# A change to a kernel

A Trainium2 kernel in Tile for eight cores. Each change is traced through the code before it is run; then its result is given, and at the end why.

## The kernel

This version passes the check below.

~~~python
import concourse.bass as bass
from concourse import mybir
from concourse.libnrt import PhysicalAddress, get_dma_mask_from_physical, logical_to_physical_core_id
BF = mybir.dt.bfloat16
F32 = mybir.dt.float32
F16 = mybir.dt.float16
I32 = mybir.dt.int32
ACT = mybir.ActivationFunctionType
OP = mybir.AluOpType
AX = mybir.AxisListType
EPS = 1e-5
LCOL = 256 + 257
def input_shard_spec():
    return {}
def _peer(arm, dst_rank):
    lg = arm.logical
    return logical_to_physical_core_id(lg - lg % 8 + dst_rank, 0, trn_type="TRN2")
def _masks(arm, ranks, n=4):
    taken = 0
    res = []
    for rk in ranks:
        pd = _peer(arm, rk)
        free = get_dma_mask_from_physical(arm.pa.phys, pd) & ~taken
        m = [e for e in range(16) if free >> e & 1][:n]
        assert len(m) == n, (rk, m)
        mask = sum(1 << e for e in m)
        taken |= mask
        res.append((mask, PhysicalAddress.from_phys(pd)))
    return res
def kernel(tc, ins, outs):
    nc = tc.nc
    with tc.sbuf_pool(name="cst", bufs=1) as cst, \
            tc.sbuf_pool(name="wk", bufs=4) as wk, \
            tc.sbuf_pool(name="pp", bufs=4) as ppool, \
            tc.psum_pool(name="ps", bufs=4) as psw, \
            tc.psum_pool(name="po", bufs=1) as pso:
        _body(tc, nc, ins, outs[0], cst, wk, ppool, psw, pso)
def _merge(items):
    import heapq
    q = []
    for n, (start, gen) in enumerate(items):
        heapq.heappush(q, (start, n, gen))
    while q:
        t, n, gen = heapq.heappop(q)
        try:
            d = next(gen)
        except StopIteration:
            continue
        heapq.heappush(q, (t + (1.0 if d is None else d), n, gen))
def _drain(gen):
    for _ in gen:
        pass
def _body(tc, nc, ins, out, cst, wk, ppool, psw, pso):
    x = ins["L0_attn_x"]
    V, S, G, T = nc.vector, nc.scalar, nc.gpsimd, nc.tensor
    D = nc.sync
    def ct(shape, dt, name):
        return cst.tile(shape, dt, name=name)
    sched = tc.manual_schedule(engines={mybir.EngineType.Pool, mybir.EngineType.DVE, mybir.EngineType.PE, mybir.EngineType.Activation})
    sched.__enter__()
    warm = ct([1, 1], F32, "warm")
    V.memset(warm[:], 0.0)
    S.activation(warm[:], warm[:], ACT.Tanh)
    pid = nc.partition_id()
    b = (pid >> 2).with_bounds(min_val=0, max_val=1)
    r = (pid & 3).with_bounds(min_val=0, max_val=3)
    xsb = ct([128, 8, 256], BF, "xsb")
    xv = x[:, :, :].rearrange("b (j r p) d -> p b j r d", r=4, p=128)
    hx = ct([16, 256], BF, "hx")
    xc = x[:, :, :].rearrange("b (c q) d -> (b c) q d", q=512)
    def load_x(lo, hi):
        D.dma_start(out=xsb[:, lo:hi, :], in_=xv[:, bass.ds(b, 1), lo:hi, bass.ds(r, 1), :])
    kmb = ct([128, 3, 2], BF, "kmb")
    w1 = ct([128, 2, 640], BF, "w1")
    wo2b = ct([65, 9], BF, "wo2b")
    bo1b = ct([64, 1], BF, "bo1b")
    w2 = ct([128, 5, 256], BF, "w2")
    b1b = ct([128, 5], BF, "b1b")
    b2b = ct([9, 256], BF, "b2b")
    gb = ct([128, 2, 256], BF, "gb")
    bob = ct([128, 256], BF, "bob")
    wq = ct([128, 2, 256], BF, "wq")
    wkx = ct([128, 2, 257], BF, "wkx")
    bqb = ct([128, 2], BF, "bqb")
    wv = ct([128, 2, 256], BF, "wv")
    wo = ct([128, 2, 256], BF, "wo")
    bvb = ct([128, 2], BF, "bvb")
    A = nc.scalar
    W1 = ins["L0_ffn_W1"]
    W2 = ins["L0_ffn_W2"]
    B1i = ins["L0_ffn_b1"]
    bc = lambda t: t.rearrange("(o d) -> o d", o=1).broadcast_to([128, 256])
    A.dma_start(out=kmb[:], in_=ins["L0_ffn_mix_kernel"].rearrange("t (h f) -> f t h", h=2))
    load_x(0, 2)
    A.dma_start(out=w1[:, :, 512:576], in_=ins["L0_ffn_Wo1"].rearrange("(h f) m -> f h m", h=2))
    A.dma_start(out=w1[:, :, 576:640], in_=W1[8].rearrange("(h f) m -> f h m", h=2))
    for h in range(2):
        A.dma_start(out=w1[:, h, 0:512].rearrange("f (p m) -> f p m", p=8), in_=W1[0:8, h * 128:(h + 1) * 128, :].rearrange("p f m -> f p m"))
    ql = ((r * 128 + 511) & 511).with_bounds(min_val=0, max_val=511)
    qr = ((r * 128 + 128) & 511).with_bounds(min_val=0, max_val=511)
    c0 = b * 8
    cl = (c0 + ((r + 3) >> 2)).with_bounds(min_val=0, max_val=9)
    cr = (c0 + ((r + 1) >> 2)).with_bounds(min_val=0, max_val=9)
    D.dma_start(out=hx[1:8, :], in_=xc[bass.ds(cl, 7), bass.ds(ql, 1), :])
    D.dma_start(out=hx[0:1, :], in_=xc[bass.ds(c0, 1), bass.ds(ql, 1), :])
    D.dma_start(out=hx[8:15, :], in_=xc[bass.ds(cr, 7), bass.ds(qr, 1), :])
    D.dma_start(out=hx[15:16, :], in_=xc[bass.ds(c0 + 7, 1), bass.ds(qr, 1), :])
    load_x(2, 8)
    D.dma_start(out=bo1b[:], in_=ins["L0_ffn_bo1"].rearrange("(m o) -> m o", o=1))
    D.dma_start(out=wo2b[0:64, :], in_=ins["L0_ffn_Wo2"][:, :])
    D.dma_start(out=wo2b[64:65, :], in_=ins["L0_ffn_bo2"].rearrange("(o p) -> o p", o=1))
    D.dma_start(out=w2[:, 0:4, :], in_=W2[0:8].rearrange("(c t) m d -> (t m) c d", t=2))
    D.dma_start(out=w2[64:128, 4, :], in_=W2[8])
    D.dma_start(out=b1b[0:64, 0:4], in_=B1i[0:8].rearrange("(c t) m -> t m c", t=2)[0])
    D.dma_start(out=b1b[64:128, 0:4], in_=B1i[0:8].rearrange("(c t) m -> t m c", t=2)[1])
    D.dma_start(out=b1b[64:128, 4:5], in_=B1i[8:9].rearrange("p m -> m p"))
    D.dma_start(out=b2b[:], in_=ins["L0_ffn_b2"][:, :])
    D.dma_start(out=gb[:, 0, :], in_=bc(ins["L0_ffn_gamma"]))
    D.dma_start(out=gb[:, 1, :], in_=bc(ins["L0_ffn_beta"]))
    D.dma_start(out=wo[:], in_=ins["L0_attn_Wo"].rearrange("(h k) e -> k h e", h=2))
    D.dma_start(out=wv[:], in_=ins["L0_attn_Wv"].rearrange("(h k) e -> k h e", h=2))
    D.dma_start(out=bvb[:], in_=ins["L0_attn_bv"].rearrange("(h k) -> k h", h=2))
    D.dma_start(out=bob[:], in_=bc(ins["L0_attn_bo"]))
    D.dma_start(out=wq[:], in_=ins["L0_attn_Wq"].rearrange("(h k) e -> k h e", h=2))
    D.dma_start(out=wkx[:, :, 0:256], in_=ins["L0_attn_Wk"].rearrange("(h k) e -> k h e", h=2))
    D.dma_start(out=wkx[:, :, 256:257], in_=ins["L0_attn_bk"].rearrange("(h k o) -> k h o", h=2, o=1))
    D.dma_start(out=bqb[:], in_=ins["L0_attn_bq"].rearrange("(h k) -> k h", h=2))
    onb = ct([128, 128], BF, "onb")
    V.memset(onb[:], 1.0)
    idb = ct([128, 128], BF, "idb")
    idh = ct([128, 128], F16, "idh")
    G.affine_select(out=idb[:], in_=onb[:], pattern=[[-1, 128]], compare_op=OP.is_equal, fill=0.0, base=0, channel_multiplier=1)
    mhalf = ct([128, 8], F32, "mhalf")
    V.memset(mhalf[:], -0.5)
    vt = ct([16, 4], F32, "vt")
    V.memset(vt[:], 1.0)
    G.affine_select(out=vt[:], in_=vt[:], pattern=[[100, 4]], compare_op=OP.not_equal, fill=0.0, base=0, channel_multiplier=1)
    G.affine_select(out=vt[:], in_=vt[:], pattern=[[100, 4]], compare_op=OP.not_equal, fill=0.0, base=-315, channel_multiplier=1)
    ramp = ct([128, 9], F32, "ramp")
    for p in range(9):
        V.memset(ramp[:, p:p + 1], 9.0 - p)
    t32 = [ct([128, 128], F32, f"t32{i}") for i in range(4)]
    hkb = [ct([128, 640], BF, f"hkb{i}") for i in range(4)]
    for i in range(4):
        G.memset(t32[i][64:128, :], 1.0)
        V.memset(hkb[i][:, 512:576], 0.0)
    V.tensor_copy(idh[:], idb[:])
    valid = ct([16, 1], F32, "valid")
    kmf = ct([128, 6], F32, "kmf")
    dg = ct([128, 6, 128], BF, "dg")
    wo2 = ct([128, 9], F32, "wo2")
    bo1 = ct([64, 1], F32, "bo1")
    gh = ct([128, 256], BF, "gh")
    bh = ct([128, 256], F32, "bh")
    xT = ct([128, 2, 8, 130], F16, "xT")
    xT2 = ct([128, 2, 8, 130], F16, "xT2")
    hL = ct([128, 9, 2], F16, "hL")
    hR = ct([128, 9, 2], F16, "hR")
    edge = [ct([128, 2, 2], F16, f"edge{g}") for g in range(8)]
    x1 = ct([128, 8, 256], F32, "x1")
    x2 = ct([128, 8, 256], F32, "x2")
    rla = ct([128, 8], F32, "rla")
    rall = ct([128, 8, 8], F32, "rall")
    stair = ct([128, 896], BF, "stair")
    msk = ct([128, 4, 128], BF, "msk")
    eall = ct([128, 8, 32], F16, "eall")
    mine = [ct([128, LCOL], BF, f"mine{i}") for i in range(8)]
    every = [ct([128, 4, LCOL], BF, f"every{i}") for i in range(8)]
    qT = [ct([128, 2, 128], BF, f"qT{i}") for i in range(8)]
    osb = [ct([128, 256], BF, f"osb{i}") for i in range(8)]
    orx = [ct([128, 8, 256], BF, f"orx{i}") for i in range(8)]
    orx2 = [nc.dram_tensor(f"orx2_{i}", [128, 8, 256], BF) for i in range(8)]
    crowR = ct([128, 256], BF, "crowR")
    V.memset(hL[:], 0.0)
    V.memset(hR[:], 0.0)
    V.memset(wo2[:], 0.0)
    V.memset(w2[0:64, 4, :], 0.0)
    V.memset(crowR[:], 0.0)
    for g in range(8):
        V.memset(mine[g][:, 512:513], 1.0)
    B1 = ct([128, 45], BF, "B1")
    V.memset(B1[:], 0.0)
    onf = ct([128, 128], F32, "onf")
    nob = ct([128, 128], BF, "nob")
    V.memset(onf[:], 1.0)
    V.memset(nob[:], -1.0)
    V.tensor_copy(kmf[:], kmb[:].rearrange("f t h -> f (t h)"))
    for i in range(6):
        V.tensor_scalar(dg[:, i, :], idb[:], kmf[:, i:i + 1], None, op0=OP.mult)
    def consts2b():
        V.tensor_copy(bo1[:], bo1b[:])
        V.tensor_copy(wo2[0:65, :], wo2b[:])
        yield
    def consts3():
        G.affine_select(out=stair[:].rearrange("p (a c) -> p a c", c=128), in_=onb[:].unsqueeze(1).broadcast_to([128, 7, 128]), pattern=[[128, 7], [1, 128]], compare_op=OP.is_ge, fill=0.0, base=-384, channel_multiplier=-1)
        for kt in range(4):
            yield 2.0
            G.tensor_copy(msk[:, kt, :], stair[:, bass.ds((r + (3 - kt)) * 128, 128)])
    def pt(shape, dt=F32, name="w"):
        return psw.tile(shape, dt, name=name, tag="w", bufs=3)
    def ln_stats(srcs, parts, name, plus=0.0, after=0.75):
        n = len(srcs)
        mv = wk.tile([128, n, 2], F32, name=name + "mv", tag="mv", bufs=16)
        for i, s in enumerate(srcs):
            st = wk.tile([128, 6], F32, name=name + "st", tag="st", bufs=16)
            V.bn_stats(st[:parts], s)
            V.bn_aggr(mv[:parts, i, :], st[:parts])
        rs = wk.tile([128, n], F32, name=name + "rs", tag="rs", bufs=16)
        V.tensor_scalar(rs[:parts], mv[:parts, :, 1], EPS, None, op0=OP.add)
        yield 0.25 + 0.4 * n
        G.tensor_tensor(rs[:parts], rs[:parts], mhalf[:parts, :n], op=OP.pow)
        if plus is None:
            return rs, mv
        yield 0.55 + 0.16 * n
        nb = wk.tile([128, n], F32, name=name + "nb", tag="nb", bufs=16)
        V.scalar_tensor_tensor(nb[:parts], mv[:parts, :, 0], -1.0, rs[:parts], op0=OP.mult, op1=OP.mult)
        if plus:
            V.tensor_scalar(nb[:parts], nb[:parts], plus, None, op0=OP.add)
        return rs, nb
    def halo1():
        rs, nb = yield from ln_stats([hx[:]], 16, "h")
        xlh = wk.tile([16, 256], F16, name="xlh", tag="xlh", bufs=1)
        V.tensor_copy(valid[:], vt[:, bass.ds(r, 1)])
        V.tensor_scalar(nb[:16], nb[:16], valid[:], None, op0=OP.mult)
        V.tensor_scalar(rs[:16], rs[:16], valid[:], None, op0=OP.mult)
        V.tensor_scalar(xlh[:], hx[:], rs[:16, 0:1], nb[:16, 0:1], op0=OP.mult, op1=OP.add)
        yield 0.6
        ph = pt([128, 2, 16], F16, "ph")
        for h in range(2):
            T.transpose(ph[:, h, :], xlh[:, h * 128:(h + 1) * 128], idh[:16, :16])
        yield 0.3
        V.tensor_copy(xT[:, :, :, 0], ph[:, :, 0:8])
        V.tensor_copy(xT[:, :, :, 129], ph[:, :, 8:16])
    xlns = {}
    def ffn_a(js, src, which):
        rs, nb = yield from ln_stats([src(j) for j in js], 128, f"a{which}")
        yield 0.25
        for i, j in enumerate(js):
            xln = wk.tile([128, 256], F16, name="xln", tag=f"xln{min(which, 2)}", bufs=8)
            G.tensor_scalar(xln[:], src(j), rs[:, i:i + 1], nb[:, i:i + 1], op0=OP.mult, op1=OP.add)
            xlns[which, j] = xln
            yield 0.55
    def ffn_t(j, xTt, which):
        xln = xlns[which, j]
        p = pt([128, 2, 128], F16, "ptr")
        for h in range(2):
            T.transpose(p[:, h, :], xln[:, h * 128:(h + 1) * 128], idh[:])
        yield 0.35
        if which >= 2:
            V.tensor_copy(edge[j][:].rearrange("p e h -> p h e"), p[:, :, 0:128:127])
        S.copy(xTt[:, :, j, 1:129], p[:])
    def ffn_b(j, xTt, which, src, dst):
        par = j % 4
        xln = xlns[which, j]
        pm = pt([128, 2, 128], F32, "pm")
        for h in range(2):
            for t in range(3):
                T.matmul(pm[:, h, :], lhsT=dg[:, t * 2 + h, :], rhs=xTt[:, h, j, t:t + 128], start=t == 0, stop=t == 2)
        yield 0.65
        xm = wk.tile([128, 2, 128], F16, name="xm", tag="xm")
        S.copy(xm[:], pm[:])
        yield 0.5
        pz = pt([128, 128], F32, "pz")
        for h in range(2):
            T.matmul(pz[:], lhsT=w1[:, h, 512:640], rhs=xm[:, h, :], start=h == 0, stop=h == 1)
        yield 0.4
        S.activation(t32[par][0:64, :], pz[0:64, :], ACT.Tanh, bias=bo1[:])
        yield 0.5
        hb = psw.tile([128, 128], F32, name="hb", tag="hb", bufs=1)
        sc = hb[:, 0:9]
        T.matmul(sc, lhsT=t32[par][:], rhs=wo2[:], start=True, stop=True)
        p8 = hb[:, 16:80]
        for h in range(2):
            T.matmul(p8, lhsT=xm[:, h, :], rhs=w1[:, h, 576:640], start=h == 0, stop=h == 1)
        hp = psw.tile([128, 512], F32, name="hp", tag="s", bufs=2)
        for h in range(2):
            T.matmul(hp[:], lhsT=xm[:, h, :], rhs=w1[:, h, 0:512], start=h == 0, stop=h == 1)
        yield 0.35
        mx = wk.tile([128, 2], F32, name="mx", tag="mx")
        eq = wk.tile([128, 9], F32, name="eq", tag="eq")
        V.tensor_reduce(mx[:, 0:1], sc, axis=AX.X, op=OP.max)
        V.scalar_tensor_tensor(eq[:], sc, mx[:, 0:1], ramp[:], op0=OP.is_equal, op1=OP.mult)
        V.tensor_reduce(mx[:, 1:2], eq[:], axis=AX.X, op=OP.max)
        hk = hkb[par]
        V.tensor_scalar(hk[:, 512:521], eq[:], mx[:, 1:2], None, op0=OP.is_equal)
        yield 0.9
        V.tensor_tensor(hk[:, 0:512].rearrange("p (c m) -> p c m", c=8), hp[:].rearrange("p (c m) -> p c m", c=8),
                        hk[:, 512:520].unsqueeze(2).broadcast_to([128, 8, 64]), op=OP.mult)
        V.tensor_tensor(hk[:, 576:640], p8, hk[:, 520:521].broadcast_to([128, 64]), op=OP.mult)
        yield 0.9
        hm = wk.tile([128, 5, 128], BF, name="hm", tag="hm")
        pk = pt([128, 5, 128], BF, "pk")
        for c in range(5):
            T.transpose(pk[:, c, :], hk[:, c * 128:(c + 1) * 128], idb[:])
        yield 0.5
        S.copy(hm[:], pk[:])
        xb = wk.tile([128, 256], F32, name="xb", tag="xb")
        G.tensor_tensor(xb[:], src, bh[:], op=OP.add)
        yield 0.8
        pc = psw.tile([128, 256], F32, name="pc", tag="pc", bufs=1)
        T.matmul(pc[:], lhsT=idh[:], rhs=xln[:], start=True, stop=False)
        for c in range(5):
            T.matmul(pc[:], lhsT=hm[:, c, :], rhs=w2[:, c, :], start=False, stop=c == 4)
        yield 1.0
        rs, mv = yield from ln_stats([pc[:]], 128, f"b{which}", None)
        t2 = wk.tile([128, 256], F32, name="t2", tag="t2")
        V.scalar_tensor_tensor(t2[:], pc[:], mv[:, 0, 0:1], gh[:], op0=OP.subtract, op1=OP.mult)
        yield 0.9
        V.scalar_tensor_tensor(dst, t2[:], rs[:, 0:1], xb[:], op0=OP.mult, op1=OP.add)
    Aw = ct([128, 2, 256], BF, "Aw")
    wvo = ct([128, 2, 256], BF, "wvo")
    cq = ct([128, 2], F32, "cq")
    cst_row = ct([128, 256], F32, "crow")
    def fold0():
        bsm = ct([9, 256], F32, "bsm")
        V.tensor_copy(B1[0:64, 0:44:11], b1b[0:64, 0:4])
        V.tensor_copy(B1[64:128, 1:45:11], b1b[64:128, 0:4])
        V.tensor_copy(B1[64:128, 44:45], b1b[64:128, 4:5])
        V.tensor_copy(bsm[:], b2b[:])
        yield 0.6
        pb = pt([9, 256], F32, "pb")
        for c in range(5):
            T.matmul(pb[:], lhsT=B1[:, c * 9:(c + 1) * 9], rhs=w2[:, c, :], start=c == 0, stop=c == 4)
        yield 1.0
        V.tensor_tensor(w2[0:9, 4, :], pb[:], bsm[:], op=OP.add)
    def fold0b():
        V.tensor_scalar(bh[:], gb[:, 1, :], 0.5, None, op0=OP.mult)
        V.tensor_scalar(gh[:], gb[:, 0, :], 0.5, None, op0=OP.mult)
        yield
    woT = ct([128, 2, 256], BF, "woT")
    def fold1():
        pw = pt([128, 2, 2, 128], BF, "pw")
        for v in range(2):
            for d in range(2):
                T.transpose(pw[:, v, d, :], wo[:, d, v * 128:(v + 1) * 128], idb[:])
        yield 0.5
        S.copy(woT[:], pw[:].rearrange("p v d c -> p v (d c)"))
        yield 0.7
        pv = pt([128, 2, 256], F32, "pv")
        for e in range(2):
            for v in range(2):
                T.matmul(pv[:, e, :], lhsT=wv[:, v, e * 128:(e + 1) * 128], rhs=woT[:, v, :], start=v == 0, stop=v == 1)
        yield 0.9
        S.copy(wvo[:], pv[:])
        yield 0.7
        pr = pt([128, 256], F32, "pr")
        for v in range(2):
            T.matmul(pr[:], lhsT=bvb[:, v:v + 1].broadcast_to([128, 128]), rhs=woT[:, v, :], start=v == 0, stop=False)
        for e in range(2):
            T.matmul(pr[:], lhsT=nob[:], rhs=wvo[:, e, :], start=False, stop=e == 1)
        yield 0.9
        V.tensor_tensor(cst_row[:], pr[:], bob[:], op=OP.add)
        hi = ct([128, 256], BF, "hi")
        V.tensor_copy(hi[:], cst_row[:])
        V.tensor_copy(crowR[0:1, :], hi[0:1, :])
        V.tensor_tensor(crowR[32:33, :], cst_row[32:33, :], hi[32:33, :], op=OP.subtract)
    def fold2():
        sA = ct([128, 2], F32, "sA")
        rk = ct([128, 2], F32, "rk")
        gk = ct([128, 2], F32, "gk")
        for e in range(2):
            pa = pt([128, 257], F32, "pa")
            for k in range(2):
                T.matmul(pa[:], lhsT=wq[:, k, e * 128:(e + 1) * 128], rhs=wkx[:, k, :], start=k == 0, stop=k == 1)
            yield 0.6
            V.tensor_reduce(sA[:, e:e + 1], pa[:, 0:256], axis=AX.X, op=OP.add)
            V.tensor_tensor(sA[:, e:e + 1], pa[:, 256:257], sA[:, e:e + 1], op=OP.subtract)
            V.tensor_scalar(sA[:, e:e + 1], sA[:, e:e + 1], 1.0 / 256, None, op0=OP.mult)
            V.tensor_scalar(Aw[:, e, :], pa[:, 0:256], sA[:, e:e + 1], 1.0 / 16, op0=OP.add, op1=OP.mult)
            yield 0.6
        V.tensor_reduce(rk[:], wkx[:, :, 0:256], axis=AX.X, op=OP.add)
        V.tensor_tensor(rk[:], wkx[:, :, 256], rk[:], op=OP.subtract)
        V.tensor_tensor(gk[:], rk[:], bqb[:], op=OP.mult)
        yield 1.2
        pq = pt([128, 8], F32, "pq")
        for k in range(2):
            T.matmul(pq[:, 0:1], lhsT=onf[:], rhs=gk[:, k:k + 1], start=k == 0, stop=k == 1)
        for d in range(2):
            for k in range(2):
                T.matmul(pq[:, 1 + d:2 + d], lhsT=wkx[:, k, d * 128:(d + 1) * 128], rhs=bqb[:, k:k + 1], start=k == 0, stop=k == 1)
            for k in range(2):
                T.matmul(pq[:, 3 + d:4 + d], lhsT=Aw[:, k, d * 128:(d + 1) * 128], rhs=onb[:, 0:1], start=k == 0, stop=k == 1)
        yield 0.6
        g0 = ct([128, 1], F32, "g0")
        V.tensor_scalar(g0[:], pq[:, 0:1], 1.0 / 256, None, op0=OP.mult)
        V.tensor_scalar(cq[:], pq[:, 1:3], g0[:], 1.0 / 16, op0=OP.add, op1=OP.mult)
        V.tensor_tensor(cq[:], cq[:], pq[:, 3:5], op=OP.subtract)
    def kslice(kt, h):
        return every[kt // 4][:, kt % 4, h * 128:(h + 1) * 128]
    def vslice(kt):
        return every[kt // 4][:, kt % 4, 256:513]
    ov = out[:, :, :].rearrange("b (j r p) d -> b p r j d", r=4, p=128)
    with tc.collective(replica_groups=[list(range(8))],
                       shared_outs=[hL[:], hR[:], rall[:], eall[:]] + [e[:] for e in every] + [o[:] for o in orx + orx2], sems=27) as cc:
        kvsem, edsem, osem = cc.sems[0:8], cc.sems[8:16], cc.sems[16:24]
        fsem, e2sem, o2sem = cc.sems[24], cc.sems[25], cc.sems[26]
        def proj(j):
            rs, nb = yield from ln_stats([x1[:, j, :]], 128, "p", 1.0)
            yield 0.35
            y = wk.tile([128, 256], BF, name="y", tag="y")
            G.tensor_scalar(y[:], x1[:, j, :], rs[:, 0:1], nb[:, 0:1], op0=OP.mult, op1=OP.add)
            yield 0.75
            p = pt([128, 2, 128], BF, "pty")
            for h in range(2):
                T.transpose(p[:, h, :], y[:, h * 128:(h + 1) * 128], idb[:])
            m = mine[j]
            yT = m[:, 0:256].rearrange("p (h t) -> p h t", h=2)
            yield 0.35
            S.copy(m[:, 0:256], p[:].rearrange("p h t -> p (h t)"))
            yield 0.5
            pv = pt([128, 256], F32, "pvv")
            T.matmul(pv[:], lhsT=onb[:], rhs=crowR[:], start=True, stop=False)
            for e in range(2):
                T.matmul(pv[:], lhsT=yT[:, e, :], rhs=wvo[:, e, :], start=False, stop=e == 1)
            pq = pt([128, 2, 128], F32, "pqq")
            for d in range(2):
                for e in range(2):
                    T.matmul(pq[:, d, :], lhsT=Aw[:, e, d * 128:(d + 1) * 128], rhs=yT[:, e, :], start=e == 0, stop=e == 1)
            yield 0.55
            S.copy(m[:, 256:512], pv[:])
            for d in range(2):
                S.activation(qT[j][:, d, :], pq[:, d, :], ACT.Identity, bias=cq[:, d:d + 1])
            yield 0.6
            for arm in tc.SwitchCoreId([mybir.EngineType.Pool], n=128):
                rank = arm.logical % 8
                base = rank - rank % 4
                tr = []
                for mask, pa in _masks(arm, [base + i for i in range(4)]):
                    tr.append(bass.RemoteDMATransfer(dma_engine_mask=mask, srcs=[m[:]], dsts=[bass.Dst(every[j][:, rank % 4, :], rid=pa.rid, pnc=pa.pnc, write_sem=kvsem[j].sem)], alu_op=bass.HOSTGEN_ALU_COPY))
                cc.remote_dma_fused(tr)
        n_soft = [0]
        Os = {}
        def unit(j, u, first, last):
            if first:
                cc.wait_inc(kvsem[j], 16, acquire=[every[j][:]], expected_ns=4000)
                Os[j] = pso.tile([128, 257], F32, name="O", tag="O")
            O = Os[j]
            s = psw.tile([128, 512], F32, name="s", tag="s", bufs=2)
            for n in range(4):
                for h in range(2):
                    T.matmul(s[:, n * 128:(n + 1) * 128], lhsT=kslice(4 * u + n, h), rhs=qT[j][:, h, :], start=h == 0, stop=h == 1)
            yield 0.65
            a = ppool.tile([128, 512], F32, name="a", tag="a")
            n_soft[0] += 1
            if n_soft[0] % 4 == 3:
                S.activation(a[:], s[:], ACT.Abs)
            else:
                V.tensor_scalar(a[:].bitcast(I32), s[:].bitcast(I32), 0x7FFFFFFF, None, op0=OP.bitwise_and)
            yield 0.75
            P = ppool.tile([128, 512], BF, name="P", tag="P")
            S.activation(P[:], a[:], ACT.Exp)
            yield 0.6
            if u == j:
                V.tensor_tensor(P[:], P[:], msk[:].rearrange("p k q -> p (k q)"), op=OP.mult)
                yield 0.45
            for n in range(4):
                T.matmul(O[:], lhsT=P[:, n * 128:(n + 1) * 128], rhs=vslice(4 * u + n), start=first and n == 0, stop=last and n == 3)
            if last:
                yield 0.7
                yield from attn_end(j, O)
        def attn_end(j, O):
            V.reciprocal(rla[:, j:j + 1], O[:, 256:257])
            V.scalar_tensor_tensor(x2[:, j, :], O[:, 0:256], rla[:, j:j + 1], x1[:, j, :], op0=OP.mult, op1=OP.add)
            yield 0.5
            yield from ffn_a([j], lambda j: x2[:, j, :], 2)
            yield from ffn_t(j, xT2, 2)
            yield 0.4
            for arm in tc.SwitchCoreId([mybir.EngineType.Pool], n=128):
                rank = arm.logical % 8
                base, rr = rank - rank % 4, rank % 4
                (mr, par_), (ml, pal) = _masks(arm, [base + (rr + 1) % 4, base + (rr + 3) % 4])
                lo = j + (1 if rr == 3 else 0)
                ro = j + (0 if rr == 0 else 1)
                cc.remote_dma_fused([
                    bass.RemoteDMATransfer(dma_engine_mask=mr, srcs=[edge[j][:, 1]], dsts=[bass.Dst(hL[:, lo, :], rid=par_.rid, pnc=par_.pnc, write_sem=edsem[j].sem)], alu_op=bass.HOSTGEN_ALU_COPY),
                    bass.RemoteDMATransfer(dma_engine_mask=ml, srcs=[edge[j][:, 0]], dsts=[bass.Dst(hR[:, ro, :], rid=pal.rid, pnc=pal.pnc, write_sem=edsem[j].sem)], alu_op=bass.HOSTGEN_ALU_COPY)])
        def ffn1a(js):
            yield from ffn_a(js, lambda j: xsb[:, j, :], 1)
        def ffn1(j):
            yield from ffn_t(j, xT, 1)
            yield 0.5
            yield from ffn_b(j, xT, 1, xsb[:, j, :], x1[:, j, :])
            yield 0.6
            yield from proj(j)
        def store(j, rx):
            for bb in range(2):
                D.dma_start(out=ov[bb, :, :, j, :], in_=rx[:, 4 * bb:4 * bb + 4, :])
        waited = set()
        def ffn2(j):
            for k in (j, j + 1):
                if k < 8 and k not in waited:
                    waited.add(k)
                    cc.wait_inc(edsem[k], 8, acquire=[hL[:, k:k + 2], hR[:, k:k + 2]], expected_ns=3000)
            V.tensor_copy(xT2[:, :, j, 0], hL[:, j, :])
            V.tensor_copy(xT2[:, :, j, 129], hR[:, j + 1, :])
            yield 0.3
            yield from ffn_b(j, xT2, 2, x2[:, j, :], osb[j][:])
            yield 0.6
            cc.remote_dma_broadcast_einops(orx[j][:], osb[j][:], remote_sem=osem[j], repeat="R p f -> S p R f")
            yield 3.0
            cc.wait_inc(osem[j], 16, acquire=[orx[j][:]])
            store(j, orx[j])
        def flags():
            cc.remote_dma_broadcast_einops(rall[:], rla[:], remote_sem=fsem, repeat="R p f -> S p R f")
            yield
        T1 = [TF1 + DF1 * j for j in range(8)]
        plan = [(4.3, ffn1a([0, 1])), (5.9, halo1()), (7.6, consts2b()), (7.8, ffn1a([2, 3])), (8.4, ffn1a([4, 5, 6, 7])),
                (12.0, fold0()), (12.8, fold0b()), (14.3, fold1()), (16.2, fold2()), (17.5, consts3())]
        plan += [(T1[j], ffn1(j)) for j in range(8)]
        for j in range(8):
            order = list(range(j + 1)) if j < 4 else [j] + list(range(j))
            plan += [(AT[j] + AP[j] * i, unit(j, u, i == 0, i == j)) for i, u in enumerate(order)]
        plan += [(F2T[j], ffn2(j)) for j in range(8)]
        plan += [(AT[7] + 8 * AP[7] + 5.0, flags())]
        _merge(plan)
        sched.__exit__(None, None, None)
        cc.wait_inc(fsem, 16, acquire=[rall[:]])
        ok = ct([128, 64], F32, "ok")
        okm = ct([128, 1], BF, "okm")
        V.tensor_scalar(ok[:], rall[:].rearrange("p r j -> p (r j)"), 1e-30, None, op0=OP.is_gt)
        V.tensor_reduce(okm[:], ok[:], axis=AX.X, op=OP.min)
        pf = pt([1, 1], F32, "pf")
        T.matmul(pf[:], lhsT=okm[:], rhs=onb[:, 0:1], start=True, stop=True)
        fl = ct([1, 1], I32, "fl")
        V.tensor_copy(fl[:], pf[:])
        fv = nc.values_load(fl[0:1, 0:1], min_val=0, max_val=128)
        with tc.If(fv < THRESH):
            slow(tc, nc, V, S, G, T, ct, psw, pt, wk, ppool, pso, kslice, vslice, qT, msk, idb, x1, x2)
            for j in range(8):
                _drain(ffn_a([j], lambda j: x2[:, j, :], 3))
                _drain(ffn_t(j, xT2, 3))
            ed2 = ct([128, 2, 8, 2], F16, "ed2")
            V.tensor_copy(ed2[:, 0].rearrange("p s h -> p h s"), xT2[:, :, :, 1])
            V.tensor_copy(ed2[:, 1].rearrange("p s h -> p h s"), xT2[:, :, :, 128])
            cc.remote_dma_broadcast_einops(eall[:], ed2[:].rearrange("p e s h -> p (e s h)"), remote_sem=e2sem, repeat="R p f -> S p R f")
            cc.wait_inc(e2sem, 16, acquire=[eall[:]])
            ev = eall[:].rearrange("p r (e s h) -> p r e s h", e=2, s=8)
            for e, off in ((1, 3), (0, 1)):
                pd = ct([128, 10, 2], F16, f"pad{e}")
                V.memset(pd[:], 0.0)
                nb = (b * 4 + ((r + off) & 3)).with_bounds(min_val=0, max_val=7)
                V.tensor_copy(pd[:, 1:9, :], ev[:, bass.ds(nb, 1), e, :, :].rearrange("p r s h -> p (r s) h"))
                st = ((r + 3) >> 2).with_bounds(min_val=0, max_val=1) if e else (1 + ((r + 1) >> 2)).with_bounds(min_val=1, max_val=2)
                V.tensor_copy(xT2[:, :, :, 0 if e else 129], pd[:, bass.ds(st, 8), :].rearrange("p s h -> p h s"))
            for j in range(8):
                _drain(ffn_b(j, xT2, 3, x2[:, j, :], osb[j][:]))
                cc.remote_dma_broadcast_einops(orx2[j][:], osb[j][:], remote_sem=o2sem, repeat="R p f -> S p R f")
            cc.wait_inc(o2sem, 128, acquire=[o[:] for o in orx2])
            for j in range(8):
                store(j, orx2[j])
THRESH = 128
TF1, DF1 = 7.6, 3.6
AT = [26.5, 30.0, 33.5, 37.0, 41.6, 47.2, 54.0, 62.5]
AP = [1.1, 1.1, 1.1, 1.12, 1.12, 1.12, 1.2, 1.4]
F2T = [57.0, 61.0, 65.0, 69.0, 72.5, 75.5, 80.5, 83.0]
def slow(tc, nc, V, S, G, T, ct, psw, pt, wk, ppool, pso, kslice, vslice, qT, msk, idb, x1, x2):
    mq = ct([128, 4, 128], BF, "mq")
    p = pt([128, 4, 128], BF, "pmq")
    for kt in range(4):
        T.transpose(p[:, kt, :], msk[:, kt, :], idb[:])
    V.tensor_copy(mq[:], p[:])
    def scores(j, u):
        s = pt([128, 512], F32, "s")
        for n in range(4):
            for h in range(2):
                T.matmul(s[:, n * 128:(n + 1) * 128], lhsT=qT[j][:, h, :], rhs=kslice(4 * u + n, h), start=h == 0, stop=h == 1)
        a = ppool.tile([128, 512], F32, name="a", tag="a")
        V.tensor_scalar(a[:].bitcast(I32), s[:].bitcast(I32), 0x7FFFFFFF, None, op0=OP.bitwise_and)
        if u == j:
            V.tensor_tensor(a[:], a[:], mq[:].rearrange("p k q -> p (k q)"), op=OP.mult)
        return a
    for j in range(8):
        nm = wk.tile([128, 9], F32, name="nm", tag="nm")
        for u in range(j + 1):
            a = scores(j, u)
            V.tensor_reduce(nm[:, u:u + 1], a[:], axis=AX.X, op=OP.max)
        V.tensor_reduce(nm[:, 8:9], nm[:, 0:j + 1], axis=AX.X, op=OP.max)
        V.tensor_scalar(nm[:, 8:9], nm[:, 8:9], -1.0, None, op0=OP.mult)
        O = pso.tile([128, 257], F32, name="O", tag="O")
        for u in range(j + 1):
            a = scores(j, u)
            P = ppool.tile([128, 512], BF, name="P", tag="P")
            S.activation(P[:], a[:], ACT.Exp, bias=nm[:, 8:9])
            if u == j:
                V.tensor_tensor(P[:], P[:], mq[:].rearrange("p k q -> p (k q)"), op=OP.mult)
            pp = pt([128, 4, 128], BF, "pp")
            for n in range(4):
                T.transpose(pp[:, n, :], P[:, n * 128:(n + 1) * 128], idb[:])
            PT = ppool.tile([128, 4, 128], BF, name="PT", tag="PT", bufs=2)
            V.tensor_copy(PT[:], pp[:])
            for n in range(4):
                T.matmul(O[:], lhsT=PT[:, n, :], rhs=vslice(4 * u + n), start=u == 0 and n == 0, stop=u == j and n == 3)
        rl = wk.tile([128, 1], F32, name="rl", tag="rl")
        V.reciprocal(rl[:], O[:, 256:257])
        V.scalar_tensor_tensor(x2[:, j, :], O[:, 0:256], rl[:], x1[:, j, :], op0=OP.mult, op1=OP.add)
~~~

## The check

Each version is built for the chip and then run in the instruction-level simulator with its race detector on. The run must end, and the outputs must be finite and agree with the reference within bounds. A version can fail by a data race, a semaphore race, a deadlock, NaN or inf, wrong values, a read of memory that it has not written, or a refusal by the build. The simulator fills memory that was never written with NaN and refuses most reads of bytes that still belong to an earlier tile. Tile gives a tile its slot at its first write; tiles of one tag take their slots in the order in which the code first writes them, while other ready work may be reordered; a deadlock over slots is found when the kernel is built. The race detector takes semaphore waits and drains, with what follows from them, as order. Queue order serves between TensorE's matmuls and transposes, except in the row-tile case below; on another engine it does not order a compute instruction's write after an earlier compute instruction's read, whatever the distance. It also counts as data races, when nothing orders them, two engines on one PSUM bank and 32-partition quadrant, reads included; two matmuls from different row tiles of one tiling mode into one bank and quadrant; and two Pool instructions in which different Q7 cores both read or both write the same 16 partitions, the cores being counted from each operand's start partition. A wait on an engine's compute instruction covers its earlier compute instructions. Most reads of SBUF or PSUM bytes last written under another tensor's name are refused, padding included.

## Change 1, to the kernel above

~~~diff
--- before.py
+++ after.py
@@ -39,14 +39,21 @@
     import heapq
     q = []
     for n, (start, gen) in enumerate(items):
-        heapq.heappush(q, (start, n, gen))
+        heapq.heappush(q, (start, n, gen, None))
     while q:
-        t, n, gen = heapq.heappop(q)
+        t, n, gen, cond = heapq.heappop(q)
+        if cond is not None and not cond():
+            assert t < 1000
+            heapq.heappush(q, (t + 0.1, n, gen, cond))
+            continue
         try:
             d = next(gen)
         except StopIteration:
             continue
-        heapq.heappush(q, (t + (1.0 if d is None else d), n, gen))
+        if callable(d):
+            heapq.heappush(q, (t, n, gen, d))
+        else:
+            heapq.heappush(q, (t + (1.0 if d is None else d), n, gen, None))
 def _drain(gen):
     for _ in gen:
         pass
@@ -56,10 +63,14 @@
     D = nc.sync
     def ct(shape, dt, name):
         return cst.tile(shape, dt, name=name)
-    sched = tc.manual_schedule(engines={mybir.EngineType.Pool, mybir.EngineType.DVE, mybir.EngineType.PE, mybir.EngineType.Activation})
+    sched = tc.manual_schedule(engines={mybir.EngineType.Pool, mybir.EngineType.DVE, mybir.EngineType.PE, mybir.EngineType.Activation, mybir.EngineType.SP})
     sched.__enter__()
     warm = ct([1, 1], F32, "warm")
     V.memset(warm[:], 0.0)
+    hL = ct([128, 9, 2], F16, "hL")
+    hR = ct([128, 9, 2], F16, "hR")
+    V.memset(hL[:], 0.0)
+    V.memset(hR[:], 0.0)
     S.activation(warm[:], warm[:], ACT.Tanh)
     pid = nc.partition_id()
     b = (pid >> 2).with_bounds(min_val=0, max_val=1)
@@ -76,7 +87,7 @@
     bo1b = ct([64, 1], BF, "bo1b")
     w2 = ct([128, 5, 256], BF, "w2")
     b1b = ct([128, 5], BF, "b1b")
-    b2b = ct([9, 256], BF, "b2b")
+    b2b = ct([73, 256], BF, "b2b")
     gb = ct([128, 2, 256], BF, "gb")
     bob = ct([128, 256], BF, "bob")
     wq = ct([128, 2, 256], BF, "wq")
@@ -109,12 +120,11 @@
     D.dma_start(out=bo1b[:], in_=ins["L0_ffn_bo1"].rearrange("(m o) -> m o", o=1))
     D.dma_start(out=wo2b[0:64, :], in_=ins["L0_ffn_Wo2"][:, :])
     D.dma_start(out=wo2b[64:65, :], in_=ins["L0_ffn_bo2"].rearrange("(o p) -> o p", o=1))
-    D.dma_start(out=w2[:, 0:4, :], in_=W2[0:8].rearrange("(c t) m d -> (t m) c d", t=2))
-    D.dma_start(out=w2[64:128, 4, :], in_=W2[8])
-    D.dma_start(out=b1b[0:64, 0:4], in_=B1i[0:8].rearrange("(c t) m -> t m c", t=2)[0])
-    D.dma_start(out=b1b[64:128, 0:4], in_=B1i[0:8].rearrange("(c t) m -> t m c", t=2)[1])
-    D.dma_start(out=b1b[64:128, 4:5], in_=B1i[8:9].rearrange("p m -> m p"))
-    D.dma_start(out=b2b[:], in_=ins["L0_ffn_b2"][:, :])
+    D.dma_start(out=w2[0:64, 0:5, :], in_=W2[0:9:2].rearrange("c m d -> m c d"))
+    D.dma_start(out=w2[64:128, 0:4, :], in_=W2[1:9:2].rearrange("c m d -> m c d"))
+    D.dma_start(out=b1b[0:64, 0:5], in_=B1i[0:9:2].rearrange("c m -> m c"))
+    D.dma_start(out=b1b[64:128, 0:4], in_=B1i[1:9:2].rearrange("c m -> m c"))
+    D.dma_start(out=b2b[64:73, :], in_=ins["L0_ffn_b2"][:, :])
     D.dma_start(out=gb[:, 0, :], in_=bc(ins["L0_ffn_gamma"]))
     D.dma_start(out=gb[:, 1, :], in_=bc(ins["L0_ffn_beta"]))
     D.dma_start(out=wo[:], in_=ins["L0_attn_Wo"].rearrange("(h k) e -> k h e", h=2))
@@ -138,12 +148,12 @@
     G.affine_select(out=vt[:], in_=vt[:], pattern=[[100, 4]], compare_op=OP.not_equal, fill=0.0, base=-315, channel_multiplier=1)
     ramp = ct([128, 9], F32, "ramp")
     for p in range(9):
-        V.memset(ramp[:, p:p + 1], 9.0 - p)
+        V.memset(ramp[:, p:p + 1], float(2 ** (8 - p)))
     t32 = [ct([128, 128], F32, f"t32{i}") for i in range(4)]
     hkb = [ct([128, 640], BF, f"hkb{i}") for i in range(4)]
     for i in range(4):
         G.memset(t32[i][64:128, :], 1.0)
-        V.memset(hkb[i][:, 512:576], 0.0)
+        V.memset(hkb[i][:, 576:640], 0.0)
     V.tensor_copy(idh[:], idb[:])
     valid = ct([16, 1], F32, "valid")
     kmf = ct([128, 6], F32, "kmf")
@@ -154,8 +164,6 @@
     bh = ct([128, 256], F32, "bh")
     xT = ct([128, 2, 8, 130], F16, "xT")
     xT2 = ct([128, 2, 8, 130], F16, "xT2")
-    hL = ct([128, 9, 2], F16, "hL")
-    hR = ct([128, 9, 2], F16, "hR")
     edge = [ct([128, 2, 2], F16, f"edge{g}") for g in range(8)]
     x1 = ct([128, 8, 256], F32, "x1")
     x2 = ct([128, 8, 256], F32, "x2")
@@ -171,51 +179,56 @@
     orx = [ct([128, 8, 256], BF, f"orx{i}") for i in range(8)]
     orx2 = [nc.dram_tensor(f"orx2_{i}", [128, 8, 256], BF) for i in range(8)]
     crowR = ct([128, 256], BF, "crowR")
-    V.memset(hL[:], 0.0)
-    V.memset(hR[:], 0.0)
     V.memset(wo2[:], 0.0)
-    V.memset(w2[0:64, 4, :], 0.0)
-    V.memset(crowR[:], 0.0)
+    V.memset(w2[64:128, 4, :], 0.0)
+    G.memset(crowR[:], 0.0)
     for g in range(8):
         V.memset(mine[g][:, 512:513], 1.0)
-    B1 = ct([128, 45], BF, "B1")
-    V.memset(B1[:], 0.0)
+    B1 = ct([128, 640], BF, "B1")
+    G.memset(B1[:], 0.0)
     onf = ct([128, 128], F32, "onf")
     nob = ct([128, 128], BF, "nob")
-    V.memset(onf[:], 1.0)
-    V.memset(nob[:], -1.0)
+    G.memset(onf[:], 1.0)
+    G.memset(nob[:], -1.0)
     V.tensor_copy(kmf[:], kmb[:].rearrange("f t h -> f (t h)"))
     for i in range(6):
         V.tensor_scalar(dg[:, i, :], idb[:], kmf[:, i:i + 1], None, op0=OP.mult)
     def consts2b():
         V.tensor_copy(bo1[:], bo1b[:])
         V.tensor_copy(wo2[0:65, :], wo2b[:])
+        done.add("wo2")
         yield
     def consts3():
         G.affine_select(out=stair[:].rearrange("p (a c) -> p a c", c=128), in_=onb[:].unsqueeze(1).broadcast_to([128, 7, 128]), pattern=[[128, 7], [1, 128]], compare_op=OP.is_ge, fill=0.0, base=-384, channel_multiplier=-1)
         for kt in range(4):
             yield 2.0
             G.tensor_copy(msk[:, kt, :], stair[:, bass.ds((r + (3 - kt)) * 128, 128)])
+        done.add("msk")
     def pt(shape, dt=F32, name="w"):
         return psw.tile(shape, dt, name=name, tag="w", bufs=3)
-    def ln_stats(srcs, parts, name, plus=0.0, after=0.75):
+    def ln_stats(srcs, parts, name, plus=0.0):
         n = len(srcs)
         mv = wk.tile([128, n, 2], F32, name=name + "mv", tag="mv", bufs=16)
+        sts = []
         for i, s in enumerate(srcs):
             st = wk.tile([128, 6], F32, name=name + "st", tag="st", bufs=16)
             V.bn_stats(st[:parts], s)
-            V.bn_aggr(mv[:parts, i, :], st[:parts])
+            sts.append(st)
+            yield 0.36
+        yield 0.15
+        for i in range(n):
+            V.bn_aggr(mv[:parts, i, :], sts[i][:parts])
+        yield 0.1 + 0.08 * n
         rs = wk.tile([128, n], F32, name=name + "rs", tag="rs", bufs=16)
         V.tensor_scalar(rs[:parts], mv[:parts, :, 1], EPS, None, op0=OP.add)
-        yield 0.25 + 0.4 * n
+        yield 0.2
         G.tensor_tensor(rs[:parts], rs[:parts], mhalf[:parts, :n], op=OP.pow)
         if plus is None:
             return rs, mv
-        yield 0.55 + 0.16 * n
         nb = wk.tile([128, n], F32, name=name + "nb", tag="nb", bufs=16)
-        V.scalar_tensor_tensor(nb[:parts], mv[:parts, :, 0], -1.0, rs[:parts], op0=OP.mult, op1=OP.mult)
-        if plus:
-            V.tensor_scalar(nb[:parts], nb[:parts], plus, None, op0=OP.add)
+        G.tensor_tensor(nb[:parts], mv[:parts, :, 0], rs[:parts], op=OP.mult)
+        G.tensor_scalar(nb[:parts], nb[:parts], -1.0, plus, op0=OP.mult, op1=OP.add)
+        yield 0.9 + 0.16 * n
         return rs, nb
     def halo1():
         rs, nb = yield from ln_stats([hx[:]], 16, "h")
@@ -231,15 +244,16 @@
         yield 0.3
         V.tensor_copy(xT[:, :, :, 0], ph[:, :, 0:8])
         V.tensor_copy(xT[:, :, :, 129], ph[:, :, 8:16])
+        done.add("halo")
     xlns = {}
+    done = set()
     def ffn_a(js, src, which):
         rs, nb = yield from ln_stats([src(j) for j in js], 128, f"a{which}")
-        yield 0.25
         for i, j in enumerate(js):
             xln = wk.tile([128, 256], F16, name="xln", tag=f"xln{min(which, 2)}", bufs=8)
             G.tensor_scalar(xln[:], src(j), rs[:, i:i + 1], nb[:, i:i + 1], op0=OP.mult, op1=OP.add)
             xlns[which, j] = xln
-            yield 0.55
+            yield 0.55 if len(js) < 4 else 3.0
     def ffn_t(j, xTt, which):
         xln = xlns[which, j]
         p = pt([128, 2, 128], F16, "ptr")
@@ -251,6 +265,7 @@
         S.copy(xTt[:, :, j, 1:129], p[:])
     def ffn_b(j, xTt, which, src, dst):
         par = j % 4
+        yield lambda: "halo" in done
         xln = xlns[which, j]
         pm = pt([128, 2, 128], F32, "pm")
         for h in range(2):
@@ -264,6 +279,7 @@
         for h in range(2):
             T.matmul(pz[:], lhsT=w1[:, h, 512:640], rhs=xm[:, h, :], start=h == 0, stop=h == 1)
         yield 0.4
+        yield lambda: "wo2" in done
         S.activation(t32[par][0:64, :], pz[0:64, :], ACT.Tanh, bias=bo1[:])
         yield 0.5
         hb = psw.tile([128, 128], F32, name="hb", tag="hb", bufs=1)
@@ -275,28 +291,33 @@
         hp = psw.tile([128, 512], F32, name="hp", tag="s", bufs=2)
         for h in range(2):
             T.matmul(hp[:], lhsT=xm[:, h, :], rhs=w1[:, h, 0:512], start=h == 0, stop=h == 1)
-        yield 0.35
+        yield 0.3
         mx = wk.tile([128, 2], F32, name="mx", tag="mx")
         eq = wk.tile([128, 9], F32, name="eq", tag="eq")
         V.tensor_reduce(mx[:, 0:1], sc, axis=AX.X, op=OP.max)
-        V.scalar_tensor_tensor(eq[:], sc, mx[:, 0:1], ramp[:], op0=OP.is_equal, op1=OP.mult)
-        V.tensor_reduce(mx[:, 1:2], eq[:], axis=AX.X, op=OP.max)
+        yield 0.2
+        hs = wk.tile([128, 576], BF, name="hs", tag="hs")
+        S.copy(hs[:, 512:576], p8)
+        S.copy(hs[:, 0:512], hp[:])
+        V.scalar_tensor_tensor(eq[:], sc, mx[:, 0:1], ramp[:], op0=OP.is_equal, op1=OP.mult, accum_out=mx[:, 1:2])
+        yield 0.3
         hk = hkb[par]
-        V.tensor_scalar(hk[:, 512:521], eq[:], mx[:, 1:2], None, op0=OP.is_equal)
-        yield 0.9
-        V.tensor_tensor(hk[:, 0:512].rearrange("p (c m) -> p c m", c=8), hp[:].rearrange("p (c m) -> p c m", c=8),
-                        hk[:, 512:520].unsqueeze(2).broadcast_to([128, 8, 64]), op=OP.mult)
-        V.tensor_tensor(hk[:, 576:640], p8, hk[:, 520:521].broadcast_to([128, 64]), op=OP.mult)
-        yield 0.9
+        V.tensor_scalar(hk[:, 576:585], eq[:], 2.0, mx[:, 1:2], op0=OP.mult, op1=OP.is_gt)
+        yield 0.3
+        V.tensor_tensor(hk[:, 0:576].rearrange("p (c m) -> p c m", c=9), hs[:].rearrange("p (c m) -> p c m", c=9),
+                        hk[:, 576:585].unsqueeze(2).broadcast_to([128, 9, 64]), op=OP.mult)
+        yield 0.6
         hm = wk.tile([128, 5, 128], BF, name="hm", tag="hm")
         pk = pt([128, 5, 128], BF, "pk")
         for c in range(5):
             T.transpose(pk[:, c, :], hk[:, c * 128:(c + 1) * 128], idb[:])
         yield 0.5
         S.copy(hm[:], pk[:])
+        yield lambda: "gb" in done
         xb = wk.tile([128, 256], F32, name="xb", tag="xb")
         G.tensor_tensor(xb[:], src, bh[:], op=OP.add)
         yield 0.8
+        yield lambda: "w2" in done
         pc = psw.tile([128, 256], F32, name="pc", tag="pc", bufs=1)
         T.matmul(pc[:], lhsT=idh[:], rhs=xln[:], start=True, stop=False)
         for c in range(5):
@@ -305,27 +326,26 @@
         rs, mv = yield from ln_stats([pc[:]], 128, f"b{which}", None)
         t2 = wk.tile([128, 256], F32, name="t2", tag="t2")
         V.scalar_tensor_tensor(t2[:], pc[:], mv[:, 0, 0:1], gh[:], op0=OP.subtract, op1=OP.mult)
-        yield 0.9
+        yield 0.8
         V.scalar_tensor_tensor(dst, t2[:], rs[:, 0:1], xb[:], op0=OP.mult, op1=OP.add)
     Aw = ct([128, 2, 256], BF, "Aw")
     wvo = ct([128, 2, 256], BF, "wvo")
     cq = ct([128, 2], F32, "cq")
     cst_row = ct([128, 256], F32, "crow")
     def fold0():
-        bsm = ct([9, 256], F32, "bsm")
-        V.tensor_copy(B1[0:64, 0:44:11], b1b[0:64, 0:4])
-        V.tensor_copy(B1[64:128, 1:45:11], b1b[64:128, 0:4])
-        V.tensor_copy(B1[64:128, 44:45], b1b[64:128, 4:5])
-        V.tensor_copy(bsm[:], b2b[:])
-        yield 0.6
-        pb = pt([9, 256], F32, "pb")
+        G.tensor_copy(B1[0:64, 64:585:130], b1b[0:64, 0:5])
+        G.tensor_copy(B1[64:128, 65:456:130], b1b[64:128, 0:4])
+        yield 0.5
+        pb = pt([128, 256], F32, "pb")
         for c in range(5):
-            T.matmul(pb[:], lhsT=B1[:, c * 9:(c + 1) * 9], rhs=w2[:, c, :], start=c == 0, stop=c == 4)
+            T.matmul(pb[:], lhsT=B1[:, c * 128:(c + 1) * 128], rhs=w2[:, c, :], start=c == 0, stop=c == 4)
         yield 1.0
-        V.tensor_tensor(w2[0:9, 4, :], pb[:], bsm[:], op=OP.add)
+        V.tensor_tensor(w2[64:73, 4, :], pb[64:73, :], b2b[64:73, :], op=OP.add)
+        done.add("w2")
     def fold0b():
-        V.tensor_scalar(bh[:], gb[:, 1, :], 0.5, None, op0=OP.mult)
         V.tensor_scalar(gh[:], gb[:, 0, :], 0.5, None, op0=OP.mult)
+        G.tensor_scalar(bh[:], gb[:, 1, :], 0.5, 0.0, op0=OP.mult, op1=OP.add)
+        done.add("gb")
         yield
     woT = ct([128, 2, 256], BF, "woT")
     def fold1():
@@ -349,29 +369,37 @@
         for e in range(2):
             T.matmul(pr[:], lhsT=nob[:], rhs=wvo[:, e, :], start=False, stop=e == 1)
         yield 0.9
-        V.tensor_tensor(cst_row[:], pr[:], bob[:], op=OP.add)
+        S.copy(cst_row[:], pr[:])
+        yield 0.6
         hi = ct([128, 256], BF, "hi")
-        V.tensor_copy(hi[:], cst_row[:])
-        V.tensor_copy(crowR[0:1, :], hi[0:1, :])
-        V.tensor_tensor(crowR[32:33, :], cst_row[32:33, :], hi[32:33, :], op=OP.subtract)
+        G.tensor_tensor(cst_row[:], cst_row[:], bob[:], op=OP.add)
+        G.tensor_copy(hi[:], cst_row[:])
+        G.tensor_copy(crowR[0:1, :], hi[0:1, :])
+        G.tensor_tensor(crowR[32:33, :], cst_row[32:33, :], hi[32:33, :], op=OP.subtract)
+        done.add("crow")
     def fold2():
         sA = ct([128, 2], F32, "sA")
         rk = ct([128, 2], F32, "rk")
         gk = ct([128, 2], F32, "gk")
+        pas = ct([128, 2, 257], F32, "pas")
+        rks = ct([128, 256], F32, "rks")
+        for k in range(2):
+            S.activation(rks[:], wkx[:, k, 0:256], ACT.Identity, accum_out=rk[:, k:k + 1])
         for e in range(2):
             pa = pt([128, 257], F32, "pa")
             for k in range(2):
                 T.matmul(pa[:], lhsT=wq[:, k, e * 128:(e + 1) * 128], rhs=wkx[:, k, :], start=k == 0, stop=k == 1)
             yield 0.6
-            V.tensor_reduce(sA[:, e:e + 1], pa[:, 0:256], axis=AX.X, op=OP.add)
-            V.tensor_tensor(sA[:, e:e + 1], pa[:, 256:257], sA[:, e:e + 1], op=OP.subtract)
-            V.tensor_scalar(sA[:, e:e + 1], sA[:, e:e + 1], 1.0 / 256, None, op0=OP.mult)
-            V.tensor_scalar(Aw[:, e, :], pa[:, 0:256], sA[:, e:e + 1], 1.0 / 16, op0=OP.add, op1=OP.mult)
+            S.activation(pas[:, e, 0:256], pa[:, 0:256], ACT.Identity, accum_out=sA[:, e:e + 1])
+            S.copy(pas[:, e, 256:257], pa[:, 256:257])
             yield 0.6
-        V.tensor_reduce(rk[:], wkx[:, :, 0:256], axis=AX.X, op=OP.add)
-        V.tensor_tensor(rk[:], wkx[:, :, 256], rk[:], op=OP.subtract)
-        V.tensor_tensor(gk[:], rk[:], bqb[:], op=OP.mult)
-        yield 1.2
+        G.tensor_tensor(sA[:], pas[:, :, 256], sA[:], op=OP.subtract)
+        G.tensor_scalar(sA[:], sA[:], 1.0 / 256, 0.0, op0=OP.mult, op1=OP.add)
+        G.tensor_tensor(rk[:], wkx[:, :, 256], rk[:], op=OP.subtract)
+        G.tensor_tensor(gk[:], rk[:], bqb[:], op=OP.mult)
+        for e in range(2):
+            G.tensor_scalar(Aw[:, e, :], pas[:, e, 0:256], sA[:, e:e + 1], 1.0 / 16, op0=OP.add, op1=OP.mult)
+        yield 2.5
         pq = pt([128, 8], F32, "pq")
         for k in range(2):
             T.matmul(pq[:, 0:1], lhsT=onf[:], rhs=gk[:, k:k + 1], start=k == 0, stop=k == 1)
@@ -385,6 +413,7 @@
         V.tensor_scalar(g0[:], pq[:, 0:1], 1.0 / 256, None, op0=OP.mult)
         V.tensor_scalar(cq[:], pq[:, 1:3], g0[:], 1.0 / 16, op0=OP.add, op1=OP.mult)
         V.tensor_tensor(cq[:], cq[:], pq[:, 3:5], op=OP.subtract)
+        done.add("cq")
     def kslice(kt, h):
         return every[kt // 4][:, kt % 4, h * 128:(h + 1) * 128]
     def vslice(kt):
@@ -396,7 +425,6 @@
         fsem, e2sem, o2sem = cc.sems[24], cc.sems[25], cc.sems[26]
         def proj(j):
             rs, nb = yield from ln_stats([x1[:, j, :]], 128, "p", 1.0)
-            yield 0.35
             y = wk.tile([128, 256], BF, name="y", tag="y")
             G.tensor_scalar(y[:], x1[:, j, :], rs[:, 0:1], nb[:, 0:1], op0=OP.mult, op1=OP.add)
             yield 0.75
@@ -408,19 +436,14 @@
             yield 0.35
             S.copy(m[:, 0:256], p[:].rearrange("p h t -> p (h t)"))
             yield 0.5
+            yield lambda: "crow" in done
             pv = pt([128, 256], F32, "pvv")
             T.matmul(pv[:], lhsT=onb[:], rhs=crowR[:], start=True, stop=False)
             for e in range(2):
                 T.matmul(pv[:], lhsT=yT[:, e, :], rhs=wvo[:, e, :], start=False, stop=e == 1)
-            pq = pt([128, 2, 128], F32, "pqq")
-            for d in range(2):
-                for e in range(2):
-                    T.matmul(pq[:, d, :], lhsT=Aw[:, e, d * 128:(d + 1) * 128], rhs=yT[:, e, :], start=e == 0, stop=e == 1)
-            yield 0.55
+            yield 0.5
             S.copy(m[:, 256:512], pv[:])
-            for d in range(2):
-                S.activation(qT[j][:, d, :], pq[:, d, :], ACT.Identity, bias=cq[:, d:d + 1])
-            yield 0.6
+            yield 0.4
             for arm in tc.SwitchCoreId([mybir.EngineType.Pool], n=128):
                 rank = arm.logical % 8
                 base = rank - rank % 4
@@ -428,9 +451,20 @@
                 for mask, pa in _masks(arm, [base + i for i in range(4)]):
                     tr.append(bass.RemoteDMATransfer(dma_engine_mask=mask, srcs=[m[:]], dsts=[bass.Dst(every[j][:, rank % 4, :], rid=pa.rid, pnc=pa.pnc, write_sem=kvsem[j].sem)], alu_op=bass.HOSTGEN_ALU_COPY))
                 cc.remote_dma_fused(tr)
+            yield 0.5
+            yield lambda: "cq" in done
+            pq = pt([128, 2, 128], F32, "pqq")
+            for d in range(2):
+                for e in range(2):
+                    T.matmul(pq[:, d, :], lhsT=Aw[:, e, d * 128:(d + 1) * 128], rhs=yT[:, e, :], start=e == 0, stop=e == 1)
+            yield 0.55
+            for d in range(2):
+                S.activation(qT[j][:, d, :], pq[:, d, :], ACT.Identity, bias=cq[:, d:d + 1])
+            done.add(("q", j))
         n_soft = [0]
         Os = {}
         def unit(j, u, first, last):
+            yield lambda: ("q", j) in done and "msk" in done
             if first:
                 cc.wait_inc(kvsem[j], 16, acquire=[every[j][:]], expected_ns=4000)
                 Os[j] = pso.tile([128, 257], F32, name="O", tag="O")
@@ -460,6 +494,7 @@
                 yield from attn_end(j, O)
         def attn_end(j, O):
             V.reciprocal(rla[:, j:j + 1], O[:, 256:257])
+            yield 0.2
             V.scalar_tensor_tensor(x2[:, j, :], O[:, 0:256], rla[:, j:j + 1], x1[:, j, :], op0=OP.mult, op1=OP.add)
             yield 0.5
             yield from ffn_a([j], lambda j: x2[:, j, :], 2)
@@ -505,7 +540,7 @@
             yield
         T1 = [TF1 + DF1 * j for j in range(8)]
         plan = [(4.3, ffn1a([0, 1])), (5.9, halo1()), (7.6, consts2b()), (7.8, ffn1a([2, 3])), (8.4, ffn1a([4, 5, 6, 7])),
-                (12.0, fold0()), (12.8, fold0b()), (14.3, fold1()), (16.2, fold2()), (17.5, consts3())]
+                (11.4, fold0()), (12.8, fold0b()), (14.3, fold1()), (18.0, fold2()), (17.5, consts3())]
         plan += [(T1[j], ffn1(j)) for j in range(8)]
         for j in range(8):
             order = list(range(j + 1)) if j < 4 else [j] + list(range(j))
@@ -549,7 +584,7 @@
             for j in range(8):
                 store(j, orx2[j])
 THRESH = 128
-TF1, DF1 = 7.6, 3.6
+TF1, DF1 = 7.8, 3.5
 AT = [26.5, 30.0, 33.5, 37.0, 41.6, 47.2, 54.0, 62.5]
 AP = [1.1, 1.1, 1.1, 1.12, 1.12, 1.12, 1.2, 1.4]
 F2T = [57.0, 61.0, 65.0, 69.0, 72.5, 75.5, 80.5, 83.0]
~~~

### Trace

1. Hunks in order.
 - `_merge`: heap items gain a condition, polled every 0.1.
 - SP joins the manual schedule; the `hL`/`hR` memsets move up.
 - `b2b` has 73 rows; the `w2`/`b1b` loads use even/odd slices.
 - `ramp` holds powers of two; the zeroed part of `hkb` is 576:640; some memsets go to Pool; `B1` has 640 columns.
 - `ln_stats` is split up and `nb` is computed on Pool.
 - `ffn_b` gains conditions, the tile `hs` and an `accum_out`.
 - `fold0`, `fold1` and `fold2` move work to Pool and ScalarE.
 - `proj` sends before it computes `pq`; `unit` waits on `("q", j)` and `msk`; `attn_end` gains a yield of 0.2; plan times shift.

2. `_merge`. Could two heap entries compare generators or lambdas? `n` is unique per live generator, so comparison stops there. `_drain` ignores yielded lambdas, and it runs only after every flag is set. `done = set()` runs before `_merge(plan)`.

3. Can polling swap units, so that a non-first unit meets no `Os[j]`? That needs a flag later than `AT[j]`.
 - `msk`: 17.5 + 4·2.0 = 25.5, before 26.5.
 - `cq`: 18.0 + four 0.6 + 2.5 + 0.6 = 23.5. `proj(0)` reaches that condition near 22.1, polls to about 23.6, and sets `("q",0)` near 24.1.
 - `("q",j)`: T1[j] + 14.69. j=1 gives 26.0 against 30; j=3 gives 33.0 against 37; j=7 gives 47.0 against 62.5.
 
 No unit of any j ever polls.

4. Other flags and dictionary keys. `halo` is set near 8.75, so `ffn_b(0)` polls a step or so. `wo2` is at 7.6, `gb` at 12.8, `w2` at 12.9 against its use near 13.8, and `crow` at 18.6 against 20.7. For `xlns[1,j]`: j=0 at 6.85 against 7.8; j=2 at 10.35 against 14.8; j=7 at 21.15 against 32.3. Edge 7 is sent near 78.95, before `ffn2(6)` waits at 80.5.

5. Loads. `W2[0:9:2]` has 5 entries for `w2[0:64, 0:5, :]`; `W2[1:9:2]` has 4 for `w2[64:128, 0:4, :]`. The hole, rows 64:128 of chunk 4, gets `V.memset(w2[64:128, 4, :], 0.0)`. `b1b[64:128, 4]` is never written; is it read? `G.tensor_copy(B1[64:128, 65:456:130], b1b[64:128, 0:4])` stops at column 3. `b2b` is read only at 64:73, which the DMA fills.

6. `fold0` indices. 64, 194, 324, 454, 584 are columns 64, 66, 68, 70, 72 of chunks 0 to 4; 65, 195, 325, 455 are columns 65, 67, 69, 71 of chunks 0 to 3. Row 64+p of `pb` is therefore expert p's bias product. The add into `w2[64:73, 4, :]` has all operands starting at 64. In `hk`, columns 512:576 are expert 8 and 576:585 the one-hot, so the transposed chunk 4 has one-hot rows 64:72, matching. Columns 585:640 keep the memset zeros.

7. Does the new argmax choose the same expert? `eq` is 2^(8-p) at maxima and `mx[:, 1:2]` their sum. With first power 2^k, 2·2^k exceeds any sum up to 2^(k+1)-1, while a later tie doubles to at most 2^k, below the sum. Without a tie only the winner passes. The choice matches the first-maximum rule of the old ramp, given an accumulator that sums. `hs` rounds to bf16 before a product with 0 or 1, so the values are the old ones.

8. PSUM conflict: `S.copy(hs[:, 512:576], p8)` and the vector read of `sc` use one bank, `hb`, and the Trainium skill's PSUM page counts two readers on a bank and quadrant as a collision. Both views belong to one tile, and Tile serializes same-bank accesses of two engines within a tensor: reduce, then ScalarE copy, then `scalar_tensor_tensor`. `pa` and `pr` are evacuated by ScalarE alone, `pb` by VectorE alone.

9. Pool cores. `B1[64:128]` is written by cores counted from partition 64, after `G.memset(B1[:])` wrote it with others. The Trainium skill's GPSIMD page says consecutive Pool instructions are no barrier between cores. Between them lie chains such as `pow` into `rs`, then `G.tensor_tensor(nb...)` reading `rs`; that dependency's wait covers earlier Pool work, the memset included. For `crowR[32:33]`, `hi` and `cst_row` come from another core, but these are read-after-write dependencies that Tile tracks, and `G.tensor_copy(crowR[0:1, :], hi[0:1, :])` already waits for `hi`.

10. `fold2` operands. Pool reads `pas`, `wkx`, `rk`, `sA` and `bqb`, all in SBUF, none in PSUM. `rk` and `sA` get both columns from `accum_out`; `pas` column 256 comes from `S.copy`. The formulas equal the removed ones, and sums stay fp32.

11. Slots of tag `w` (3). In steady state, modulo 3.5: `ptr` 0–.35, `pqq` .14–.69, `pm` .85–1.5, `pk` 1.1–1.6, `pty` 1.39–1.74, `pz` 2.0–2.4, `pvv` 2.24–2.74. Could an attention `ptr` open fourth and have its ScalarE reader queued before all three others? The only triple is at 1.39–1.5, and `pm` is read by 1.5, before such a `ptr` (+0.35). Near 23.2 `pm`, `pk`, `pq` are open when `pty` of j=1 opens; `pm` is read at 23.3, before `pty` at 23.54. Both cases only wait.

12. `O` has one slot. For j=2 the reciprocal falls at 38.85 and, after the new yield, the last read of `O` at 39.05; for j=3 the first write to `O` is at 37+2.0 = 39.0. The write is emitted first. Is that a cycle? TensorE waits for VectorE's read, which needs only `O(2)`, `rla` and `x1`. A vector instruction emitted earlier would have to need a matmul emitted after 39.0; within 0.05 no matmul-to-vector pair exists, since those are at least 0.3 apart. It is a stall. j=3: 43.71 against 44.05, in order.

13. `hb`, `pc`, `s`. `hb` is held 0.5 and `pc` 1.89, against spacings of at least 2.5. `hp` is held 0.5, shorter than before.

14. SP order. All loads come first; stores follow `osem[j]` in j order on every core, and no sender needs SP. Space grows by roughly 8 KiB to about 197,000 bytes, against about 212,800.

15. Forecast: no certain fault was found. The riskiest new access is the ScalarE read of `p8` beside the vector read of `sc`, closed by `hb` being one tile; next is the `O` inversion of step 12, which resolves through `V.scalar_tensor_tensor(x2[:, j, :], O[:, 0:256], ...)`. A pass is expected, with slot deadlock or a Pool race the residual doubts.

Verdict before the run: it passes the check (chance of passing: 74 in 100).

### Result

The version passed the check.

## Why change 1 passed

A near version read memory that it had not written, or went out of bounds:

~~~text
concourse.bass_interp.WorkerFailure: Worker process crashed during simulation: 1 (exit code 1), 2 (exit code 1), 3 (exit code 1), 4 (exit code 1), 5 (exit code 1), 6 (exit code 1), 7 (exit code 1), 8 (exit code 1)
Worker 1 raised RuntimeError: Attempt to read data for sbuf tensor xT_216 (id: 47) accessed memory that's partially uninitialized
(The other workers' errors are in this exception's `raised`, and on stderr.)
~~~

From that version to this one (the hunks that bear on the fault; 10 others are left out):

~~~diff
--- before.py
+++ after.py
@@ -40,12 +40,19 @@
     q = []
     for n, (start, gen) in enumerate(items):
-        heapq.heappush(q, (start, n, gen))
+        heapq.heappush(q, (start, n, gen, None))
     while q:
-        t, n, gen = heapq.heappop(q)
+        t, n, gen, cond = heapq.heappop(q)
+        if cond is not None and not cond():
+            assert t < 1000
+            heapq.heappush(q, (t + 0.1, n, gen, cond))
+            continue
         try:
             d = next(gen)
         except StopIteration:
             continue
-        heapq.heappush(q, (t + (1.0 if d is None else d), n, gen))
+        if callable(d):
+            heapq.heappush(q, (t, n, gen, d))
+        else:
+            heapq.heappush(q, (t + (1.0 if d is None else d), n, gen, None))
 def _drain(gen):
     for _ in gen:
@@ -236,5 +245,7 @@
         V.tensor_copy(xT[:, :, :, 0], ph[:, :, 0:8])
         V.tensor_copy(xT[:, :, :, 129], ph[:, :, 8:16])
+        done.add("halo")
     xlns = {}
+    done = set()
     def ffn_a(js, src, which):
         rs, nb = yield from ln_stats([src(j) for j in js], 128, f"a{which}")
@@ -255,4 +266,5 @@
     def ffn_b(j, xTt, which, src, dst):
         par = j % 4
+        yield lambda: "halo" in done
         xln = xlns[which, j]
         pm = pt([128, 2, 128], F32, "pm")
~~~

Easiest place to break: slab 0's first mixing matmuls, whose `rhs=xTt[:, h, j, t:t + 128]` covers columns 0 to 129. `ffn_t` fills only 1:129; `halo1` fills columns 0 and 129. Tile draws a read-after-write dependency only on a write already emitted, so `_merge`'s emission order decides.

Recounted with the passing version's times (the near version's own are not printed), `halo1` starts at 5.9 and copies into `xT` at 5.9 + 1.95 + 0.6 + 0.3 = 8.75. `ffn1(0)` starts at 7.8 and reaches `ffn_b` at 7.8 + 0.35 + 0.5 = 8.65. Without a condition the matmul is emitted first and reads two columns per half that were never written: the near version's "sbuf tensor xT_216 ... partially uninitialized". The message names the buffer, not the reader; only the mixing matmuls of `ffn_b` read `xT`, and by these times slab 0 alone reads before the copies, since slab 1 reads at 12.15.

Here `yield lambda: "halo" in done` holds the generator, `_merge` retries it 0.1 later, and `done.add("halo")` follows both copies. The kernel before the change was safe by its times: 5.9 + 0.65 + 0.71 + 0.6 + 0.3 = 8.16, before 7.6 + 0.85 = 8.45. Splitting `ln_stats` lengthened the halo path and used up that margin.

The deciding rule, that never-written bytes are NaN and most reads of them are refused, is in the stated check and the message.

The trace in hindsight. The forecast was right. Step 4 decided it: "`halo` is set near 8.75, so `ffn_b(0)` polls a step or so". Its time recounts correctly, though step 15 ranked other places as riskier.

No step's conclusion proved false here. Step 6 has one slip of notation: the nine one-hot columns 576:585 become rows 64:73 as a slice, not 64:72.

Step 9 rested on a guess: that a Pool wait for `pow` or for `hi` separates the writes is not in the printed lines. The pass settles its Pool pairs and the `O` inversion of step 12 for the simulator and the build only; no chip run is shown.

To carry over. When a kernel's program order comes from hand-set start times and a change lengthens a producer's generator, recount its last write against the first reader's emission, and look for a condition that holds the reader until that write is emitted.
